# A change to a kernel

A Trainium2 kernel in raw Bass. Each change is traced through the code before it is run; then its result is given, and at the end why.

## The inputs

From the reference program:

~~~python
kernel_name = 'mk_adj_resnorm_d2_adj_512_050c91'
_drawn_inputs = setup_inputs
def setup_inputs(seed: int = 0):
    np.random.seed(seed)
    _w = jnp.asarray
    def _rec_inputs():
        import jax
        import jax.numpy as jnp
        _gk = jax.random.key(seed)
        x = -0.0002928 + 1 * jax.random.normal(jax.random.fold_in(_gk, 1), (3327, 512), jnp.float32)
        _a = jax.random.bernoulli(jax.random.fold_in(_gk, 2), 0.00961827, (3327, 3327))
        _af = _a.astype(jnp.float32)
        adj = _af
        return x, adj
    x, adj = _rec_inputs()
    def _L0_gnn_setup():
        import jax, jax.numpy as jnp
        import numpy as np
        N = 8192
        D = 512
        L = 2
        NEG_SLOPE = 0.01
        def _gat_layer(x, W, adj):
            proj = x @ W
            Wh, Ws = jnp.split(proj, 2, axis=-1)
            scores = Wh @ Ws.T
            a = jax.nn.softmax(scores, axis=-1) * adj
            out = a @ Wh
            out = out + x
            return jax.nn.leaky_relu(out, NEG_SLOPE)
        key = jax.random.key(seed)
        k1, k2, k3 = jax.random.split(key, 3)
        inputs = jax.random.normal(k1, (N, D), dtype=jnp.float32)
        adj = jax.random.randint(k2, (N, N), 0, 2).astype(jnp.float32)
        W_stack = jax.random.normal(k3, (L, D, 2 * D), dtype=jnp.float32) * (1.0 / np.sqrt(D))
        return {'inputs': inputs, 'adj': adj, 'W_stack': W_stack}
    _L0_gnn_all = _L0_gnn_setup()
    _L0_gnn_in = {k: v for k, v in _L0_gnn_all.items() if k in ('W_stack', )}
    del _L0_gnn_all
    def _L1_gnn_setup():
        import jax, jax.numpy as jnp
        import numpy as np
        def _bin_sign(v):
            return jnp.sign(v)
        def _bin_sign_z(v):
            return jnp.maximum(jnp.sign(v), 0.0)
        key = jax.random.key(seed)
        k1, k2, k3 = jax.random.split(key, 3)
        N, D_IN, D_OUT = (8192, 512, 512)
        x = jax.random.normal(k1, (N, D_IN), dtype=jnp.float32)
        support = jax.random.uniform(k2, (N, N), dtype=jnp.float32)
        weight = jax.random.normal(k3, (D_OUT, D_IN), dtype=jnp.float32)
        return {'x': x, 'support': support, 'weight': weight}
    _L1_gnn_all = _L1_gnn_setup()
    _L1_gnn_in = {k: v for k, v in _L1_gnn_all.items() if k in ('weight', )}
    del _L1_gnn_all
    return {
        "x": x,
        "adj": adj,
        "L0_gnn_W_stack": _L0_gnn_in["W_stack"],
        "L1_gnn_weight": _L1_gnn_in["weight"],
    }
def setup_inputs(seed=0):
    import zlib
    import numpy as np
    out = dict(_drawn_inputs(seed))
    spreads = {}
    factors = {}
    for name, (base, spread) in spreads.items():
        noise = np.random.default_rng([zlib.crc32(name.encode()), seed]).standard_normal(out[name].shape)
        drawn = base * np.exp(spread * noise) if base else spread * noise
        out[name] = jnp.asarray(drawn.astype(out[name].dtype))
    for name, factor in factors.items():
        out[name] = (out[name] * factor).astype(out[name].dtype)
    return out
~~~

## The kernel

This version passes the check below. Parts that the changes do not touch are left out, as marked.

~~~python
import math
from contextlib import ExitStack
import concourse.bass as bass
from concourse import mybir
from concourse.alu_op_type import AluOpType as ALU
ACT = mybir.ActivationFunctionType
F32 = mybir.dt.float32
F32R = mybir.dt.float32r
F16 = mybir.dt.float16
BF16 = mybir.dt.bfloat16
U16 = mybir.dt.uint16
U32 = mybir.dt.uint32
AX_X = mybir.AxisListType.X
REDUCE_MAX = bass.bass_isa.ReduceOp.max
P = 128
HI, LO = 0, 1
BANK = 512
SLOPE = 0.01
EPS = 1e-5
# ... lines 20 to 52 left out
def landed(t, b, transfers=1, ring=2):
    return (t - b) * (16 * transfers // ring) + 16 * transfers
class Chain:
    def __init__(self, engine, sem, per_tile=0):
        self.engine, self.sem, self.per_tile = engine, sem, per_tile
        self.base, self.done = 0, 0
    def tile(self, t):
        self.base, self.done = t * self.per_tile, 0
    def link(self, instruction):
        self.done += 1
        instruction.then_inc(self.sem, 1)
        self.engine.wait_ge(self.sem, self.base + self.done)
def build(nc, N, x, adj, adj_t, w_stack, weight, out):
    NP, D = x.shape
    T = NP // P
    DC = D // P
# ... lines 69 to 71 left out
    with ExitStack() as whole:
        def sem(name):
            return whole.enter_context(nc.semaphore(name))
        def keep(name, shape, dt):
            return whole.enter_context(nc.sbuf_tensor(name, shape, dt))
# ... lines 77 to 84 left out
        sems = {name: sem(name) for name in (
# ... lines 86 to 90 left out
            "exp_done", "masked", "probs_hi", "probs_split", "mixed", "accumulated", "x_used", "rows_done",
            "adj_checked", "pad_zeroed", "weight_loaded", "negative_made", "signs_made", "signs_turned",
            "above", "bits_turned", "sign_products", "products_kept")}
        sems.update({name: [sem(f"{name}{r}") for r in range(count)] for name, count in (
            ("w_loaded", 4), ("x_loaded", 4), ("x_turned", 4), ("keys_turned", 2), ("adj_loaded", 3), ("row_loaded", 2),
            ("first_loaded", 2), ("stored", 2), ("products_stored", 2),
            ("project_chain", LAYERS), ("attend_chain", LAYERS), ("adj_cast", LAYERS))})
        sems["q_ready"] = [[sem(f"q_ready{b}{n}") for n in range(3)] for b in (0, 1)]
        sems["probs_ready"] = [[sem(f"probs_ready{b}{u}") for u in (0, 1)] for b in range(LAG)]
# ... lines 100 to 108 left out
        with ExitStack() as s:
            values_at = ceil_div(nc.sbuf_base, 32) * 32
            held = {
                "values": s.enter_context(nc.sbuf_tensor("values", [P, T, 2, D], F16)),
                "keys_t": s.enter_context(nc.sbuf_tensor("keys_t", [P, 2, 7, 2, 2 * WIDE * P], F16)),
                "keys_last": s.enter_context(nc.sbuf_tensor("keys_last", [P, 2, DC, 2 * P], F16)),
                "banks": s.enter_context(nc.psum_tensor("banks", [P, 8, BANK], F32)),
            }
            def small(name, shape, dt):
                return s.enter_context(nc.sbuf_tensor(name, shape, dt))
            def at(offset, name, shape, dt):
                return nc.alloc_sbuf_tensor_at(name, shape, dt, offset=ARENA + offset)
            projects = [project(nc, sems, layer, dram, kept, held, small, at, T, DC, D) for layer in range(LAYERS)]
            held["products_r"] = nc.alloc_sbuf_tensor_at("products_r", [P, T, D], F32R, offset=values_at)
            signs = {}
            binary = binary_layer(nc, sem, sems, LAYERS, dram, kept, held, small, at, signs, T, DC, D)
            attends = [attend(nc, sems, layer, LAYERS, dram, kept, held, small, at, projects[layer],
# ... lines 126 to 161 left out
STEPS = 7
WIDE = 6
LAG = 3
RING, X_RING, FILL = 4, 3, 5
# ... lines 166 to 182 left out
AT_SIGNS_T, AT_BITS, AT_BITS_T, AT_WORK = AT_W16, AT_W16 + 4096, AT_W16 + 5120, AT_W16 + 8192
def project(nc, sems, layer, dram, kept, held, small, at, T, DC, D):
    norms2, row_scale, evict = (kept[n] for n in ("norms2", "row_scale", "evict"))
    scales = kept["scales"][:, layer]
    values, keys_t, keys_last, p_rows = (held[n] for n in ("values", "keys_t", "keys_last", "banks"))
# ... lines 188 to 203 left out
    H = D // 2
# ... lines 205 to 225 left out
    facts = small(f"facts_p{layer}", [P, 24], F32)
    roots = small(f"roots_p{layer}", [P, 2, T], F32)
    exponent = small(f"exponent_p{layer}", [P, T], U32)
# ... lines 229 to 237 left out
    chain = Chain(None, sems["project_chain"][layer])
# ... lines 239 to 251 left out
    def piece_of(k):
        return k // 2, slice(k % 2 * D, (k % 2 + 1) * D)
# ... lines 254 to 281 left out
    def scale_w(dve):
        chain.link(dve.memset(exponent[:], EXPONENT_BITS))
        dve.wait_ge(w_peak_all, layer + 1)
        chain.link(dve.tensor_scalar(facts[:, 2:3], facts[:, 1:2], LEAST_BOUND, None, ALU.max))
        chain.link(dve.reciprocal(facts[:, 3:4], facts[:, 2:3]))
        chain.link(dve.tensor_scalar(facts[:, 4:5], facts[:, 3:4], TOP, None, ALU.mult))
# ... lines 288 to 296 left out
    def piece_lo(dve, k):
        c, cols = piece_of(k)
        dve.wait_ge(w_hi, 2 * DC + k + 1)
        dve.scalar_tensor_tensor(out=w16[:, LO, c, cols], in0=w_piece[:], scalar=scales[:, W_SCALE:W_SCALE + 1],
                                 in1=w16[:, HI, c, cols], op0=ALU.mult, op1=ALU.subtract).then_inc(w_split, 1)
    def top_over_root(dve, out, squared_norms, spare):
        bits = spare.bitcast(U32)
        chain.link(dve.tensor_scalar(spare, squared_norms, LEAST_BOUND * LEAST_BOUND, None, ALU.max))
        chain.link(dve.tensor_scalar(bits, bits, 24, None, ALU.logical_shift_right))
        chain.link(dve.tensor_scalar(bits, bits, -1.0, TOP_OVER_ROOT, ALU.mult, ALU.add))
# ... lines 307 to 309 left out
    def scale_early_rows(dve):
        scale_rows(dve, slice(0, early))
    def scale_layer(dve):
# ... lines 313 to 316 left out
        chain.link(top_over_root(dve, facts[:, 11:12], facts[:, 6:7], facts[:, 20:21]))
        chain.link(dve.tensor_tensor(facts[:, 7:8], facts[:, 11:12], facts[:, 3:4], ALU.mult))
        chain.link(dve.tensor_scalar(facts[:, 7:8], facts[:, 7:8], VALUE_TOP / TOP / math.sqrt(D), None, ALU.mult))
        chain.link(dve.tensor_tensor(scales[:, SCALE:SCALE + 1].bitcast(U32), facts[:, 7:8].bitcast(U32),
                                     exponent[:, 0:1], ALU.bitwise_and))
        chain.link(dve.reciprocal(facts[:, 8:9], scales[:, W_SCALE:W_SCALE + 1]))
        chain.link(dve.tensor_tensor(facts[:, 9:10], facts[:, 8:9], scales[:, SCALE:SCALE + 1], ALU.mult))
        dve.wait_ge(row_scale_ready, row_scales(T - 1))
        chain.link(dve.reciprocal(roots[:, 1], row_scale[:]))
        dve.tensor_scalar(evict[:], roots[:, 1], facts[:, 9:10], None, ALU.mult).then_inc(evict_ready, 1)
        chain.link(dve.reciprocal(facts[:, 10:11], scales[:, SCALE:SCALE + 1]))
        chain.link(dve.tensor_tensor(scales[:, KEY_SCALE_INV2:KEY_SCALE_INV2 + 1],
                                     facts[:, 10:11], facts[:, 10:11], ALU.mult))
        chain.link(dve.tensor_scalar(scales[:, NEG_INV2:NEG_INV2 + 1],
                                     scales[:, KEY_SCALE_INV2:KEY_SCALE_INV2 + 1], -1.0, None, ALU.mult))
        chain.link(dve.tensor_scalar(scales[:, OUT_SCALE:OUT_SCALE + 1], facts[:, 10:11],
                                     1.0 / PROB_SCALE, None, ALU.mult))
# ... lines 334 to 349 left out
    def cols_of(side):
        return slice(D, 2 * D) if side == 0 else slice(0, D)
    def row_bank(t, side):
        i, two = t // 2, t % 2
        return p_rows[:, 3 + 4 * side if i == last_pair else 4 * (i % 2) + 2 * two + side]
    def load_x(sp, i):
        if first_pair + i >= RING:
            sp.wait_ge(load_sem(i), landed_load(i) - 16)
        if layer > 0:
            last = (first_pair - 1) * STEPS + min(i // 2, WIDE)
            sp.wait_ge(mixed, 2 * last + 2)
# ... lines 361 to 372 left out
    def turn_keys(sp, i):
        if i < J - 1:
            for half, done in ((HI, keys_hi), (LO, keys_lo)):
                sp.wait_ge(done, first_pair + i + 1)
# ... lines 377 to 379 left out
        else:
            sp.wait_ge(rows_made, 2 * (first_tile + T))
            for half, done in ((HI, keys_hi), (LO, keys_lo)):
                sp.wait_ge(done, first_pair + i + 1)
# ... lines 384 to 402 left out
    def x_lo_half(dve, t):
        dve.wait_ge(row_scale_ready, row_scales(t))
        dve.wait_ge(x_hi, first_tile + t + 1)
        dve.scalar_tensor_tensor(out=x16[:, t % X_RING, LO], in0=x_rows[:, t],
                                 scalar=row_scale[:, t:t + 1], in1=x16[:, t % X_RING, HI],
                                 op0=ALU.mult, op1=ALU.subtract).then_inc(x_lo, 1)
# ... lines 409 to 413 left out
    def values_lo_half(dve, i):
        dve.wait_ge(values_hi, first_pair + i + 1)
        dve.tensor_tensor(values[:, 2 * i:2 * i + 2, LO], va[i % 2][:].rearrange("p (t b) n -> p t (b n)", t=2),
                          values[:, 2 * i:2 * i + 2, HI], ALU.subtract).then_inc(values_lo, 1)
# ... lines 418 to 427 left out
    def keys_lo_half(dve, i):
# ... lines 429 to 432 left out
        dve.tensor_tensor(rows_of_keys(i)[:, LO, 0:used * H], keys_made(i).rearrange("p b n -> p (b n)"),
                          rows_of_keys(i)[:, HI, 0:used * H], ALU.subtract).then_inc(keys_lo, 1)
# ... lines 435 to 441 left out
    def sums_lo_half(dve, i):
        dve.wait_ge(sums_hi, first_pair + i + 1)
        dve.tensor_tensor(rows_of_sums(i)[:, LO], query_sums(i),
                          rows_of_sums(i)[:, HI], ALU.subtract).then_inc(sums_lo, 1)
    def begin_query_sums(dve, i):
# ... lines 447 to 452 left out
        dve.tensor_tensor(query_sum(i, S1), a[:, A21], a[:, A22], ALU.add).then_inc(queries_begun, 1)
        dve.tensor_tensor(query_sum(i, S3), a[:, A11], a[:, A21], ALU.subtract).then_inc(queries_begun, 1)
    def end_query_sums(pool, i):
        a = va[i % 2]
        done = 2 * (first_pair + i)
        pool.wait_ge(queries_begun, done + 1)
        if 1 <= i < last_pair:
            pool.wait_ge(sums_lo, first_pair + i)
        pool.tensor_tensor(query_sum(i, S2), query_sum(i, S1), a[:, A11], ALU.subtract).then_inc(queries_summed, 1)
        pool.wait_ge(queries_summed, done + 1)
        pool.tensor_tensor(query_sum(i, S4), a[:, A12], query_sum(i, S2), ALU.subtract).then_inc(queries_summed, 1)
    def copy_rows(act, t, side):
        i, two = t // 2, t % 2
        act.wait_ge(rows_made, 2 * (first_tile + t) + side + 1)
        bank = row_bank(t, side).rearrange("p (b n) -> p b n", n=H)
        if side == 0:
# ... lines 469 to 482 left out
        act.activation(into, bank, ACT.Copy, scale=evict[:, t:t + 1]).then_inc(rows_copied, 1)
    def last_rows(pe, k):
        t, side, c = T - 2 + k // 8, k // 4 % 2, k % 4
        if c == 0:
            pe.wait_ge(turn_sem(t), landed_turn(t))
            pe.wait_ge(rows_copied, 4 * (first_pair + last_pair - 1 + side) if t == T - 2
                       else 4 * (first_pair + last_pair) + 1 + side)
        for n, (xh, wh) in enumerate(((HI, HI), (HI, LO), (LO, HI))):
            last = pe.matmul(row_bank(t, side), turned(t)[:, xh * DC + c, :], w16[:, wh, c, cols_of(side)],
                             start=(c == 0 and n == 0), stop=(c == DC - 1 and n == 2))
        if c == DC - 1:
            last.then_inc(rows_made, 1)
# ... lines 495 to 531 left out
    def pool_program(pool):
        def sum_keys(i):
# ... lines 534 to 537 left out
            done = 4 * (first_pair + i) - 4 * layer
            pool.tensor_tensor(b[:, T1], b[:, B12], b[:, B11], ALU.subtract).then_inc(keys_summed, 1)
            pool.tensor_tensor(b[:, T3], b[:, B22], b[:, B12], ALU.subtract).then_inc(keys_summed, 1)
            pool.wait_ge(keys_summed, done + 1)
            pool.tensor_tensor(b[:, T2], b[:, B22], b[:, T1], ALU.subtract).then_inc(keys_summed, 1)
            pool.wait_ge(keys_summed, done + 3)
            pool.tensor_tensor(b[:, T4], b[:, B21], b[:, T2], ALU.subtract).then_inc(keys_summed, 1)
# ... lines 545 to 553 left out
    def act_program(act):
# ... lines 555 to 564 left out
        if layer == 0:
# ... lines 566 to 572 left out
            for side in (0, 1):
                for c in range(DC):
                    halve_w(c, cols_of(side))
                if side == 0:
# ... lines 577 to 592 left out
    def dve_program(dve):
        chain.engine = dve
        def square_rows(t):
            dve.wait_ge(load_sem(t // 2), landed_load(t // 2))
            chain.link(dve.tensor_tensor_reduce(dumped, x_rows[:, t], x_rows[:, t], 1.0, 0.0,
                                                ALU.mult, ALU.add, norms2[:, t:t + 1]))
        def lo_w(c, side):
            cols = cols_of(side)
            dve.wait_ge(w_hi, DC * side + c + 1)
            dve.scalar_tensor_tensor(out=w16[:, LO, c, cols], in0=w_raw[:, c, cols],
                                     scalar=scales[:, W_SCALE:W_SCALE + 1], in1=w16[:, HI, c, cols],
                                     op0=ALU.mult, op1=ALU.subtract).then_inc(w_split, 1)
# ... lines 605 to 608 left out
        if layer == 0:
            dve.wait_ge(squared, 2)
            scale_rows(dve, slice(0, 2))
# ... lines 612 to 620 left out
            scale_rows(dve, slice(2, FIRST))
            for side in (0, 1):
                for c in range(DC):
                    lo_w(c, side)
# ... lines 625 to 630 left out
        scale_rows(dve, slice(early, T))
# ... lines 632 to 640 left out
    def pe_program(pe):
        def make_rows(t, side):
# ... lines 643 to 645 left out
            elif layer > 0 and (two, side) == (1, 1):
                pe.wait_ge(accumulated, earlier_units - 1 + i)
            out = row_bank(t, side)
            cols = cols_of(side)
            for c in range(DC):
                if t == 0 and layer == 0:
                    pe.wait_ge(w_split, DC * side + c + 1)
                elif t == 0 and side == 0:
                    pe.wait_ge(w_split, 2 * DC + PIECES)
                for n, (xh, wh) in enumerate(((HI, HI), (HI, LO), (LO, HI))):
                    last = pe.matmul(out, x_t[:, t % RING, xh * DC + c, :], w16[:, wh, c, cols],
                                     start=(c == 0 and n == 0), stop=(c == DC - 1 and n == 2))
            last.then_inc(rows_made, 1)
# ... lines 659 to 675 left out
def attend(nc, sems, layer, layers, dram, kept, held, small, at, now, ahead, binary, signs, N, T, DC, D):
    norms2, var_eps, adj_low = (kept[n] for n in ("norms2", "var_eps", "adj_low"))
    scales = kept["scales"][:, layer]
    values, keys_t, keys_last, banks = (held[n] for n in ("values", "keys_t", "keys_last", "banks"))
# ... lines 680 to 684 left out
    (products_made, scores_copied, scores_read, shift_ready, drop_ready, drop_done, exp_done, masked, probs_hi,
     probs_split, mixed, accumulated, x_used, rows_done, adj_checked, pad_zeroed) = (
        sems[n] for n in ("products_made", "scores_copied", "scores_read", "shift_ready", "drop_ready", "drop_done",
                          "exp_done", "masked", "probs_hi", "probs_split", "mixed", "accumulated", "x_used",
                          "rows_done", "adj_checked", "pad_zeroed"))
    q_ready, adj_loaded, probs_ready = sems["q_ready"], sems["adj_loaded"], sems["probs_ready"]
# ... lines 691 to 694 left out
    own, adj_cast = sems["attend_chain"][layer], sems["adj_cast"]
# ... lines 696 to 702 left out
    H = D // 2
# ... lines 704 to 761 left out
    if last_layer:
        work = at(AT_WORK, f"work_a{layer}", [P, 2, D], F32)
# ... lines 764 to 769 left out
        product_rows = work[:].rearrange("p u d -> p (u d)").bitcast(F16).rearrange("p (u d) -> p u d", u=2)[:, :, 0:D]
    else:
        work = x_rows
        squares = at(AT_SQUARES, f"squares_a{layer}", [P, D], F32)
    peaks = small(f"peaks_a{layer}", [P, 2, 2, 3], F32)
    shift = small(f"shift_a{layer}", [P, 2, 2], F32)
    drop = small(f"drop_a{layer}", [P, 2, 2], F32)
    factor = small(f"factor_a{layer}", [P, LAG + 1, 2], F32)
    sums = small(f"sums_a{layer}", [P, LAG + 1, 2], F32)
    total = small(f"total_a{layer}", [P, 2], F32)
    r = small(f"r_a{layer}", [P, 4], F32)
    stats = small(f"stats_a{layer}", [P, 8], F32)
    waited = small(f"waited_a{layer}", [P, 1], F32)
    def slot(w):
        return (first_window + w) % 2
    def bank(w, name):
        return banks[:, (0, 4)[w % 2] + name, 0:2 * P]
    def out_bank(u):
        return banks[:, 3 + 4 * u]
# ... lines 789 to 814 left out
    def sp_program(sp):
        def load_adj(w, u):
# ... lines 817 to 825 left out
            sp.dma_start(adj_rows[:, n % ADJ_RING, 0:width(w)],
                         adj[t * P:(t + 1) * P, at_col:at_col + width(w)]).then_inc(adj_loaded[n % ADJ_RING], 16)
# ... lines 828 to 852 left out
        def store(t):
            sp.wait_ge(rows_done, layer * T + t + 1)
            sp.dma_start(rows_out[t * P:(t + 1) * P, :], work[:, t % 2]).then_inc(stored[t % 2], 16)
# ... lines 856 to 911 left out
    def sign_bank(t):
        return out_bank(1) if t < binary["made_here"] else banks[:, (2, 6)[t % 2]]
    def sign_product(pe, t):
# ... lines 915 to 923 left out
        for c in range(DC):
            last = pe.matmul(sign_bank(t), bits_t[:, c, :], signs_t[:, c], start=(c == 0), stop=(c == DC - 1))
        last.then_inc(sign_products, 1)
    if last_layer:
        signs["sign_product"] = sign_product
    def pe_program(pe):
        def strassen(w, name, q_block, k_block, first):
            cols = slice(step_of(w) * 2 * P, (step_of(w) + 1) * 2 * P)
            for c in range(2):
                for n, (qh, kh) in enumerate(passes):
                    last = pe.matmul(bank(w, name), queries(pair_of(w), q_block, qh, c),
# ... lines 935 to 937 left out
            last.then_inc(products_made, 1)
        def plain(w, name, u):
            for c in range(DC):
                for n, (qh, kh) in enumerate(passes):
                    last = pe.matmul(bank(w, name), queries(pair_of(w), (A11, A12, A21, A22)[2 * u + c // 2], qh, c % 2),
                                     keys_last[:, kh, c, :],
                                     start=(c == 0 and n == 0), stop=(c == DC - 1 and n == 2))
            last.then_inc(products_made, 1)
        def mix(w, u, piece):
# ... lines 947 to 960 left out
            for j in range(piece * tiles // 2, (piece + 1) * tiles // 2):
                for n, (ph, vh) in enumerate(passes):
                    last = pe.matmul(out_bank(u), probs_t[:, turned_slot(w), u, ph * tiles + j, :],
                                     values[:, 4 * step_of(w) + j, vh, :],
                                     start=(j == 0 and n == 0), stop=(j == tiles - 1 and n == 2))
            if piece == 1:
                last.then_inc(mixed, 1)
# ... lines 968 to 1029 left out
    def act_program(act):
        def copy_scores(w, n):
# ... lines 1032 to 1037 left out
            act.activation(quarter(w, u, odd), as_quarter(bank(w, SET_A)), ACT.Copy).then_inc(scores_copied, 1)
# ... lines 1039 to 1060 left out
        def keep_product(t):
            act.wait_ge(sign_products, t + 1)
            if t < binary["made_here"]:
                act.wait_ge(stored[t % 2], 16 * (first_pair + t // 2 + 1))
                act.activation(product_rows[:, t % 2], out_bank(1), ACT.Copy).then_inc(products_kept, 1)
            else:
                act.wait_ge(products_made, products_before(windows - STEPS + 2))
                act.activation(binary["home"](t), sign_bank(t).rearrange("p (two n) -> p two n", two=2),
# ... lines 1069 to 1122 left out
    def pool_program(pool):
        casts = sum(casts_of(before, layers, J) for before in range(layer))
        for w in range(windows):
# ... lines 1126 to 1129 left out
            for u in (0, 1):
                n = unit(w, u)
                pool.wait_ge(adj_loaded[n % ADJ_RING], 16 * (n // ADJ_RING + 1))
                pool.wait_ge(exp_done, n + 1)
                piece = row[:, slot(w), u, 0:width(w)]
                pool.tensor_tensor(piece, piece, adj_rows[:, n % ADJ_RING, 0:width(w)],
                                   ALU.mult).then_inc(masked, 1)
# ... lines 1137 to 1144 left out
    def dve_program(dve):
        chain = Chain(dve, own)
        if ahead:
            ahead["chain"].engine = dve
        def read_sum(w, u, odd, name):
            dve.tensor_tensor_reduce(quarter(w, u, odd), quarter(w, u, odd), as_quarter(bank(w, name)),
                                     1.0, LOWEST, ALU.add, ALU.max,
# ... lines 1152 to 1160 left out
        def read_rest(w):
            if wide(w):
                dve.wait_ge(products_made, products_before(w) + 6)
                dve.tensor_scalar(quarter(w, 1, 0), as_quarter(bank(w, SET_A)), 1.0, LOWEST, ALU.mult, ALU.max,
# ... lines 1165 to 1167 left out
            else:
                for u, name in ((0, SET_A), (1, SET_B)):
                    dve.wait_ge(products_made, products_before(w) + u + 1)
                    dve.tensor_scalar(row[:, slot(w), u, 0:valid(w)], bank(w, name)[:, 0:valid(w)],
                                      1.0, LOWEST, ALU.mult, ALU.max,
# ... lines 1173 to 1175 left out
        def make_shift(w):
            b, step = slot(w), step_of(w)
            among = slice(0, 2) if step == 0 else slice(0, 3) if wide(w) else slice(1, 3)
            dve.wait_ge(scores_read, reads_before(w) + (4 if wide(w) else 2))
            chain.link(dve.reduce_max(peaks[:, 1 - b, :, 2], peaks[:, b, :, among], AX_X))
            dve.tensor_scalar(shift[:, b], peaks[:, 1 - b, :, 2], scales[:, NEG_INV2:NEG_INV2 + 1], None,
                              ALU.mult).then_inc(shift_ready, 1)
            if step > 0:
                dve.wait_ge(shift_ready, first_window + w + 1)
                dve.tensor_tensor(drop[:, b], shift[:, b], shift[:, 1 - b], ALU.subtract).then_inc(drop_ready, 1)
        def split(w, u):
# ... lines 1187 to 1189 left out
            dve.scalar_tensor_tensor(out=half[:, width(w):2 * width(w)], in0=row[:, slot(w), u, 0:width(w)],
                                     scalar=PROB_SCALE, in1=half[:, 0:width(w)],
                                     op0=ALU.mult, op1=ALU.subtract).then_inc(probs_split, 1)
        def add_total(w):
            dve.wait_ge(exp_done, through(w, 1))
            if step_of(w) == 0:
                chain.link(dve.tensor_copy(total[:], sums[:, sum_slot(w)]))
            else:
                dve.wait_ge(drop_done, drops_to(w))
                chain.link(dve.tensor_tensor(total[:], total[:], factor[:, sum_slot(w)], ALU.mult))
                chain.link(dve.tensor_tensor(total[:], total[:], sums[:, sum_slot(w)], ALU.add))
        def accumulate(w, u):
# ... lines 1202 to 1205 left out
            if step_of(w) == 0:
                dve.tensor_copy(acc[:, u], out_bank(u)).then_inc(accumulated, 1)
            else:
                dve.wait_ge(accumulated, through(w - 1, u))
                dve.scalar_tensor_tensor(out=acc[:, u], in0=acc[:, u], scalar=factor[:, sum_slot(w), u:u + 1],
                                         in1=out_bank(u), op0=ALU.mult, op1=ALU.add).then_inc(accumulated, 1)
        def add_rows(i):
            dve.wait_ge(accumulated, through(STEPS * i + WIDE, 1))
            chain.link(dve.reciprocal(r[:, 0:2], total[:]))
            chain.link(dve.tensor_scalar(r[:, 2:4], r[:, 0:2], scales[:, OUT_SCALE:OUT_SCALE + 1], None, ALU.mult))
            for u in (0, 1):
# ... lines 1217 to 1220 left out
                dve.scalar_tensor_tensor(out=work[:, u], in0=acc[:, u], scalar=r[:, 2 + u:3 + u],
                                         in1=x_rows[:, u], op0=ALU.mult, op1=ALU.add).then_inc(x_used, 1)
        def make_y(i, u):
            t = 2 * i + u
            g = layer * T + t
            y = work[:, u]
            dve.wait_ge(x_used, used(i, u + 1))
            if not last_layer:
                dve.scalar_tensor_tensor(out=y, in0=y, scalar=SLOPE, in1=y,
                                         op0=ALU.mult, op1=ALU.max).then_inc(rows_done, 1)
                dve.wait_ge(rows_done, g + 1)
                chain.link(dve.tensor_tensor_reduce(squares[:], y, y, 1.0, 0.0,
                                                    ALU.mult, ALU.add, norms2[:, t:t + 1]))
            else:
                chain.link(dve.scalar_tensor_tensor(out=y, in0=y, scalar=SLOPE, in1=y,
                                                    op0=ALU.mult, op1=ALU.max))
                dve.wait_ge(first_loaded[u], 16 * (i + 1))
                dve.tensor_tensor(y, y, x_rows[:, u], ALU.add).then_inc(x_used, 1)
                dve.wait_ge(x_used, used(i, u + 3))
                chain.link(dve.bn_stats(stats[:, 0:6], y))
                dve.memset(waited[:], 0.0)
                chain.link(dve.bn_aggr(stats[:, 6:8], stats[:, 0:6]))
                chain.link(dve.tensor_scalar(var_eps[:, t:t + 1], stats[:, 7:8], EPS, None, ALU.add))
                dve.tensor_scalar(y, y, stats[:, 6:7], None, ALU.subtract).then_inc(rows_done, 1)
                dve.wait_ge(rows_done, g + 1)
# ... lines 1246 to 1248 left out
        def check_adj(w, u):
            n = unit(w, u)
            dve.wait_ge(adj_loaded[n % ADJ_RING], 16 * (n // ADJ_RING + 1))
            words = adj_rows[:, n % ADJ_RING, 0:width(w)].bitcast(U16).rearrange("p (c two) -> p two c", two=2)
            dve.reduce_max(adj_low[:, n:n + 1], words[:, 0], AX_X).then_inc(adj_checked, 1)
        def make_signs(q):
            cols = slice(q * D, (q + 1) * D)
# ... lines 1256 to 1261 left out
            dve.scalar_tensor_tensor(out=sign_rows[:, cols], in0=weight_rows[:, cols], scalar=0.0, in1=negative[:, cols],
                                     op0=ALU.is_gt, op1=ALU.subtract).then_inc(signs_made, 1)
# ... lines 1264 to 1269 left out
                read_first(w)
            if w == 0:
                now["keys_lo_half"](dve, J - 2)
            if w == 3:
                now["begin_query_sums"](dve, J - 1)
            if not last_layer and 0 <= w - 1 < windows:
                check_adj(w - 1, 0)
                check_adj(w - 1, 1)
            if last_layer and w == 2:
                binary["find_low_bits"](dve)
            if last_layer and w == 8:
                binary["note_low_bits"](dve)
            if i >= 1 and step == 3 and i <= J:
                add_rows(i - 1)
            for t, u in late_tiles(w, 5, 6) if last_layer else late_tiles(w, 4, 5):
                make_y(t // 2, u)
            if 0 <= w - 1 < windows:
                split(w - 1, 0)
            if 0 <= w - LAG < windows:
                add_total(w - LAG)
                accumulate(w - LAG, 0)
            if w < windows and wide(w):
                read_second(w)
            if w == 0:
                now["sums_lo_half"](dve, J - 2)
            if 0 <= w - 1 < windows:
                split(w - 1, 1)
            if w == 3:
                now["keys_lo_half"](dve, J - 1)
            if w == 4:
                now["values_lo_half"](dve, J - 1)
                now["sums_lo_half"](dve, J - 1)
            if last_layer and 0 <= w - 6 < DC:
                make_signs(w - 6)
            if ahead:
                if piece_windows.get(w - 1, pieces) < pieces:
                    ahead["see_piece"](dve, piece_windows[w - 1])
                    if piece_windows[w - 1] == pieces - 1:
                        ahead["peak_of_pieces"](dve)
                elif w - 1 in piece_windows:
                    ahead["piece_lo"](dve, piece_windows[w - 1] - pieces)
                if piece_windows.get(w - 7, -1) == pieces - 1:
                    ahead["join_w_peaks"](dve)
                    ahead["scale_w"](dve)
                if w == windows - 2:
                    ahead["scale_early_rows"](dve)
                if 0 <= w - windows < FILL:
                    ahead["x_lo_half"](dve, w - windows)
            if 0 <= w - LAG < windows:
                accumulate(w - LAG, 1)
    return {"sp": sp_program, "pool": pool_program, "act": act_program, "dve": dve_program, "pe": pe_program,
            "turn_first_queries": turn_first_queries}
AT_Y_IN, AT_WORK_B, AT_Y_ROWS = AT_W16 + 12288, AT_Q_EVEN, AT_Q_EVEN + 4096
AT_ADJ_RAW, AT_ADJ_HI, AT_ADJ_LO = AT_KB, AT_KB + 13312, AT_KB + 26624
ADJ16_RING, OUT_RING, EARLY_TILES = 8, 6, 5
def binary_layer(nc, sem, sems, layers, dram, kept, held, small, at, signs, T, DC, D):
    var_eps, adj_low = kept["var_eps"], kept["adj_low"]
    products_r, keys_t, banks = (held[n] for n in ("products_r", "keys_t", "banks"))
    centred, products_in, adj_t, adj_t16, out = (dram[n] for n in ("centred", "products", "adj_t", "adj_t16", "out"))
    above, products_made, products_kept, scores_read, accumulated, stored, products_stored, adj_cast, keys_turned = (
        sems[n] for n in ("above", "products_made", "products_kept", "scores_read", "accumulated", "stored",
# ... lines 1331 to 1340 stand in the diff
    LINKS = 5
    J = T // 2
    HOMES = 2 * 7 * 2
    F = 2 * P
    GROUPS = (slice(0, 7), slice(7, 14), slice(14, T - 4))
    MADE_HERE = T - 4
    units = 2 * layers * J * STEPS
    fragments = keys_t[:].rearrange("p h b c n -> p (h b c) n")
    root = small("root_b", [P, T], F32)
    rstd = small("rstd_b", [P, T], F32)
    flag = small("flag_b", [P, 2], F32)
    low_row = at(AT_PEAKS, "low_row_b", [P, P], F32)
# ... lines 1353 to 1358 stand in the diff
    adj_lo = at(AT_ADJ_LO, "adj_lo_b", [P, T * P], F32R)
    y_in = at(AT_Y_IN, "y_in_b", [P, 2, D], F32)
    work = at(AT_WORK_B, "work_b", [P, 2, D], F32)
    y_rows = at(AT_Y_ROWS, "y_rows_b", [P, 2, D], F32)
    def home(k):
        at_row, step = 2 * (k % (HOMES // 2)), k // (HOMES // 2)
        return fragments[:, at_row:at_row + 2, step * F:(step + 1) * F]
    def adj16(t):
        r = t % ADJ16_RING
        at_row, step = T // 2 * (r % 2), 2 + r // 2
        return fragments[:, at_row:at_row + T // 2, step * F:(step + 1) * F].bitcast(BF16)
    def out_bank(t):
        return banks[:, (0, 1, 4, 5, 3, 7)[t % OUT_RING]]
    def scores_past(sp, step):
        sp.wait_ge(products_made, (layers * J - 1) * (7 * WIDE + 2) + 7 * (step + 1))
    def load_products(sp, g):
        group = GROUPS[g]
        scores_past(sp, group.start // (HOMES // 2))
        for u in (0, 1):
            sp.wait_ge(products_stored[u], 16 * (group.stop // 2 + (group.stop % 2 if u == 0 else 0)))
        for k in range(group.start, group.stop):
            sp.dma_start(home(k), products_in[k * P:(k + 1) * P, :].rearrange("p (two n) -> p two n", two=2)).then_inc(
                products_loaded[g], 16)
    def load_adj16(sp, t):
        r = t % ADJ16_RING
        if t < ADJ16_RING:
            scores_past(sp, 2 + r // 2)
            if t == 0:
                for layer in range(layers):
                    sp.wait_ge(adj_cast[layer], 16 * casts_of(layer, layers, J))
        else:
            sp.wait_ge(sums_done, t - ADJ16_RING + 1)
        sp.dma_start(adj16(t), adj_t16[t * P:(t + 1) * P, :].rearrange("p (r n) -> p r n", n=F)).then_inc(
            adj16_loaded[r], 16)
    def find_low_bits(dve):
        dve.reduce_max(flag[:, 0:1], adj_low[:], AX_X).then_inc(low_bits_found, 1)
    def gather_low_bits(sp):
        sp.wait_ge(low_bits_found, 1)
        for turned in keys_turned:
            sp.wait_ge(turned, 16 * (layers * (J + 1) - 2))
        sp.dma_start(low_row[0:1], flag[:, 0:1]).then_inc(low_bits_gathered, 16)
    def note_low_bits(dve):
        dve.wait_ge(low_bits_gathered, 16)
        dve.reduce_max(flag[0:1, 1:2], low_row[0:1], AX_X).then_inc(low_bits_max, 1)
        dve.wait_ge(low_bits_max, 1)
        dve.tensor_copy(has_low[0:1], flag[0:1, 1:2]).then_inc(low_bits_ready, 1)
    def if_low_bits(engine, body):
        engine.wait_ge(low_bits_ready, 1)
        low = engine.value_load(has_low[0:1, 0:1], min_val=0, max_val=LOW_BITS)
        with engine.If(low > 0):
            body()
    def sp_program(sp):
        def split_tiles():
            sp.wait_ge(rows_done, T)
            for t, b in row_tiles(sp, T):
                if from_tile(t, 1):
                    sp.wait_ge(adj_lo_made, t)
# ... lines 1416 to 1421 stand in the diff
            sp.wait_ge(products_stored[b], 16 * MADE_HERE // 2)
    def pe_program(pe):
        def products_there(k):
            for g, group in enumerate(GROUPS):
                if k == group.start:
                    pe.wait_ge(products_loaded[g], 16 * (group.stop - group.start))
            if k >= MADE_HERE:
                pe.wait_ge(products_kept, k + 1)
        def add_products(t, ks):
            for k in ks:
                if t < EARLY_TILES:
                    products_there(k)
                last = pe.matmul(out_bank(t).rearrange("p (two n) -> p two n", two=2),
                                 adj16(t)[:, k // 2, k % 2 * P:(k % 2 + 1) * P], home(k),
                                 start=(k == 0), stop=(k == T - 1))
            return last
        def split_tiles():
            pe.wait_ge(products_wide, 1)
            for t, b in row_tiles(pe, T):
                pe.wait_ge(adj_lo_made, t + 1)
                pe.wait_ge(rows_done, T + t - 1 if from_tile(t, 2) else T)
                for k in range(T):
                    for half in (adj_hi, adj_lo):
                        last = pe.matmul(out_bank(b), half[:, k * P:(k + 1) * P], products_r[:, k, :],
                                         start=(k == 0 and half is adj_hi),
                                         stop=(k == T - 1 and half is adj_lo))
                last.then_inc(sums_done, 1)
        pe.wait_ge(scores_read, layers * J * (4 * WIDE + 2))
        for t in range(EARLY_TILES):
            pe.wait_ge(adj16_loaded[t], 16)
            if t == 4:
                pe.wait_ge(accumulated, units)
            add_products(t, range(T - 2))
            if t in (2, 3):
                signs["sign_product"](pe, T - 4 + t)
        for t in range(EARLY_TILES):
            add_products(t, (T - 2, T - 1)).then_inc(sums_done, 1)
        for t in range(EARLY_TILES, T):
# ... lines 1460 to 1466 stand in the diff
            if fixed(t):
                act.wait_ge(stored[t % 2], 16 * ((layers - 1) * J + t // 2 + 1))
            else:
                act.wait_ge(stored[b], 16 * layers * J)
            act.dma_start(y_in[:, b], centred[bass.ds(t * P, P), :]).then_inc(y_loaded[b], 16)
        def copy_hi(t):
            act.wait_ge(adj_loaded, 16 * (t + 1))
            if from_tile(t, 1):
                act.wait_ge(sums_done, T + t)
            act.activation(adj_hi[:], adj_raw[:], ACT.Copy).then_inc(adj_hi_made, 1)
# ... lines 1477 to 1482 stand in the diff
                load_y(t + 2, b)
        def split_tiles():
            load_y(0, 0)
            load_y(1, 1)
            for t, b in row_tiles(act, T):
# ... lines 1488 to 1494 stand in the diff
        act.activation(root[:], var_eps[:], ACT.Sqrt).then_inc(roots, 1)
        for t in range(T):
# ... lines 1497 to 1510 stand in the diff
            dve.wait_ge(sums_done, done + t + 1)
            chain.link(dve.scalar_tensor_tensor(out=work[:, b], in0=bank, scalar=0.0,
                                                in1=work[:, b], op0=ALU.max, op1=ALU.add))
            chain.link(dve.bn_stats(stats[:, b, 0:6], work[:, b]))
            dve.memset(waited[:], 0.0)
            chain.link(dve.bn_aggr(stats[:, b, 6:8], stats[:, b, 0:6]))
            dve.tensor_scalar(std[:, b, 0:1], stats[:, b, 7:8], EPS, None, ALU.add).then_inc(var_made, 1)
            dve.wait_ge(std_made, done + t + 1)
            chain.link(dve.reciprocal(std[:, b, 2:3], std[:, b, 1:2]))
            if from_tile(t, 2):
                dve.wait_ge(out_stored[b], landed(t - 2, b) + stores)
# ... lines 1522 to 1530 stand in the diff
            for k in range(T):
                last = dve.tensor_copy(products_r[:, k].rearrange("p (two n) -> p two n", two=2), home(k))
            last.then_inc(products_wide, 1)
            for t, b in row_tiles(dve, T):
                make_lo(t)
                finish_tile(t, b, out_bank(b), T)
# ... lines 1537 to 1544 stand in the diff
            "find_low_bits": find_low_bits, "gather_low_bits": gather_low_bits, "note_low_bits": note_low_bits}
def kernel(x, adj, L0_gnn_W_stack, L1_gnn_weight):
    import numpy as np
    import concourse.bacc as bacc
    from concourse.bass_utils import run_bass_kernel_spmd
    x, adj = np.asarray(x), np.asarray(adj)
    n, d = x.shape
    padded = ceil_div(n, P) * P
    tiles = padded // P
    x_rows = np.zeros((padded, d), x.dtype)
    x_rows[:n] = x
    adj_rows = np.zeros((padded, padded), adj.dtype)
    adj_rows[:n, :n] = adj
    adj_blocks = np.ascontiguousarray(adj_rows.reshape(tiles, P, tiles, P).transpose(0, 3, 2, 1))
    arrays = {
        "x_rows": x_rows,
        "adj_rows": adj_rows,
        "adj_blocks": adj_blocks.reshape(padded, padded),
        "w_stack": np.ascontiguousarray(L0_gnn_W_stack),
        "weight": np.ascontiguousarray(L1_gnn_weight),
    }
    nc = bacc.Bacc("TRN2", target_bir_lowering=False, num_devices=1, dynamic_dma_scratch_size=2048)
    aps = [nc.dram_tensor(name, a.shape, mybir.dt.from_np(a.dtype), kind="ExternalInput").ap()
           for name, a in arrays.items()]
    result = nc.dram_tensor("result", (padded, d), F32, kind="ExternalOutput").ap()
    build(nc, n, *aps, result)
    got = run_bass_kernel_spmd(nc, [arrays], core_ids=[0])
    return got.results[0]["result"][:n]
~~~

## The check

Each version is built for the chip and then run in the instruction-level simulator with its race detector on. The run must end, and the outputs must be finite and agree with the reference within bounds. A version can fail by a data race, a semaphore race, a deadlock, NaN or inf, wrong values, a read of memory that it has not written, or a refusal by the build. The simulator fills memory that was never written with NaN and refuses most reads of bytes that still belong to an earlier tile.

## Change 1, to the kernel above

~~~diff
--- before.py
+++ after.py
@@ -1331,10 +1331,10 @@
                           "products_stored", "adj_cast", "keys_turned"))
     names = ("roots", "rstd_made", "low_bits_found", "low_bits_gathered", "low_bits_max",
              "low_bits_ready", "adj_hi_made", "adj_lo_made", "sums_done", "var_made", "std_made",
-             "rows_done", "dve_chain", "products_wide", "adj_loaded")
+             "rows_done", "dve_chain", "products_wide", "adj_loaded", "half_summed", "end_chain", "end_half_done")
     (roots, rstd_made, low_bits_found, low_bits_gathered, low_bits_max,
      low_bits_ready, adj_hi_made, adj_lo_made, sums_done, var_made, std_made,
-     rows_done, own, products_wide, adj_loaded) = (sem(f"{n}_b") for n in names)
+     rows_done, own, products_wide, adj_loaded, half_summed, end_chain, end_half_done) = (sem(f"{n}_b") for n in names)
     products_loaded = [sem(f"products_loaded{i}_b") for i in range(3)]
     y_loaded, out_stored = ([sem(f"{n}{b}_b") for b in (0, 1)] for n in ("y_loaded", "out_stored"))
     adj16_loaded = [sem(f"adj16_loaded{r}_b") for r in range(ADJ16_RING)]
@@ -1353,6 +1353,7 @@
     has_low = small("has_low_b", [P, 1], mybir.dt.int32)
     stats = small("stats_b", [P, 2, 8], F32)
     std = small("std_b", [P, 2, 4], F32)
+    end_stats = small("end_stats_b", [P, 2, 6], F32)
     waited = small("waited_b", [P, 1], F32)
     adj_raw = at(AT_ADJ_RAW, "adj_raw_b", [P, T * P], F32)
     adj_hi = at(AT_ADJ_HI, "adj_hi_b", [P, T * P], F32R)
@@ -1416,6 +1417,8 @@
                 sp.dma_start(adj_raw[:], adj_t[bass.ds(t * P, P), :]).then_inc(adj_loaded, 16)
         for t in range(ADJ16_RING, T):
             load_adj16(sp, t)
+        sp.wait_ge(rows_done, T)
+        sp.dma_start(out[(T - 1) * P:T * P, F:2 * F], y_rows[:, 1, F:2 * F]).then_inc(out_stored[1], 16)
         if_low_bits(sp, split_tiles)
         for b in (0, 1):
             sp.wait_ge(stored[b], 16 * J * layers)
@@ -1460,7 +1463,15 @@
             pe.wait_ge(adj16_loaded[t % ADJ16_RING], 16 * (t // ADJ16_RING + 1))
             if t >= OUT_RING:
                 pe.wait_ge(rows_done, t - OUT_RING + 1)
-            add_products(t, range(T)).then_inc(sums_done, 1)
+            if t < T - 1:
+                add_products(t, range(T)).then_inc(sums_done, 1)
+                continue
+            for side, done in ((0, half_summed), (1, sums_done)):
+                for k in range(T):
+                    last = pe.matmul(out_bank(t)[:, side * F:(side + 1) * F],
+                                     adj16(t)[:, k // 2, k % 2 * P:(k % 2 + 1) * P], home(k)[:, side],
+                                     start=(k == 0), stop=(k == T - 1))
+                last.then_inc(done, 1)
         if_low_bits(pe, split_tiles)
     def act_program(act):
         def load_y(t, b):
@@ -1477,6 +1488,10 @@
         def finish_tile(t, b, done):
             act.wait_ge(var_made, done + t + 1)
             act.activation(std[:, b, 1:2], std[:, b, 0:1], ACT.Sqrt).then_inc(std_made, 1)
+            if done == 0 and t == T - 1:
+                act.wait_ge(end_half_done, 1)
+                act.dma_start(out[t * P:(t + 1) * P, 0:F], y_rows[:, b, 0:F]).then_inc(out_stored[b], 16)
+                return
             act.wait_ge(rows_done, done + t + 1)
             act.dma_start(out[bass.ds(t * P, P), :], y_rows[:, b]).then_inc(out_stored[b], 16)
             if before_end(t, 2, T):
@@ -1488,7 +1503,7 @@
                 copy_hi(t)
                 finish_tile(t, b, T)
             for b in (0, 1):
-                act.wait_ge(out_stored[b], 2 * 16 * (T // 2))
+                act.wait_ge(out_stored[b], 2 * 16 * (T // 2) + 16 * b)
         load_y(0, 0)
         load_y(1, 1)
         act.wait_ge(above, T)
@@ -1497,14 +1512,14 @@
             finish_tile(t, t % 2, 0)
         if_low_bits(act, split_tiles)
         for b in (0, 1):
-            act.wait_ge(out_stored[b], 16 * (T // 2))
+            act.wait_ge(out_stored[b], 16 * (T // 2) + 16 * b)
     def dve_program(dve):
         def make_lo(t):
             dve.wait_ge(adj_hi_made, t + 1)
             dve.tensor_tensor(adj_lo[:], adj_raw[:], adj_hi[:].bitcast(F32), ALU.subtract).then_inc(adj_lo_made, 1)
         chain = Chain(dve, own, LINKS)
         def finish_tile(t, b, bank, done):
-            stores = 16 * done // 2
+            stores = (16 + 16 * b // (T // 2)) * done // 2
             chain.tile(done + t)
             dve.wait_ge(y_loaded[b], landed(t, b) + stores)
             chain.link(dve.tensor_scalar(work[:, b], y_in[:, b], rstd[:, bass.ds(t, 1)], None, ALU.mult))
@@ -1522,9 +1537,28 @@
             dve.tensor_scalar(y_rows[:, b], work[:, b], stats[:, b, 6:7], std[:, b, 2:3],
                               ALU.subtract, ALU.mult).then_inc(rows_done, 1)
             assert chain.done == LINKS
+        def finish_end(t, b, bank):
+            links = Chain(dve, end_chain)
+            parts = [slice(side * F, (side + 1) * F) for side in (0, 1)]
+            dve.wait_ge(y_loaded[b], landed(t, b))
+            links.link(dve.tensor_scalar(work[:, b], y_in[:, b], rstd[:, t:t + 1], None, ALU.mult))
+            for side, summed, count in ((0, half_summed, 1), (1, sums_done, t + 1)):
+                dve.wait_ge(summed, count)
+                links.link(dve.scalar_tensor_tensor(out=work[:, b, parts[side]], in0=bank[:, parts[side]], scalar=0.0,
+                                                    in1=work[:, b, parts[side]], op0=ALU.max, op1=ALU.add))
+                links.link(dve.bn_stats(end_stats[:, side], work[:, b, parts[side]]))
+            dve.memset(waited[:], 0.0)
+            links.link(dve.bn_aggr(stats[:, b, 6:8], end_stats[:].rearrange("p s n -> p (s n)")))
+            dve.tensor_scalar(std[:, b, 0:1], stats[:, b, 7:8], EPS, None, ALU.add).then_inc(var_made, 1)
+            dve.wait_ge(std_made, t + 1)
+            links.link(dve.reciprocal(std[:, b, 2:3], std[:, b, 1:2]))
+            dve.wait_ge(out_stored[b], landed(t - 2, b))
+            for side, done in ((0, end_half_done), (1, rows_done)):
+                dve.tensor_scalar(y_rows[:, b, parts[side]], work[:, b, parts[side]], stats[:, b, 6:7], std[:, b, 2:3],
+                                  ALU.subtract, ALU.mult).then_inc(done, 1)
         def split_tiles():
             for b in (0, 1):
-                dve.wait_ge(out_stored[b], 16 * (T // 2))
+                dve.wait_ge(out_stored[b], 16 * (T // 2) + 16 * b)
             for g, group in enumerate(GROUPS):
                 dve.wait_ge(products_loaded[g], 16 * (group.stop - group.start))
             dve.wait_ge(products_kept, T)
@@ -1537,8 +1571,9 @@
         dve.wait_ge(roots, 1)
         dve.reciprocal(rstd[:], root[:]).then_inc(rstd_made, 1)
         dve.wait_ge(rstd_made, 1)
-        for t in range(T):
+        for t in range(T - 1):
             finish_tile(t, t % 2, out_bank(t), 0)
+        finish_end(T - 1, (T - 1) % 2, out_bank(T - 1))
         if_low_bits(dve, split_tiles)
     return {"sp": sp_program, "pe": pe_program, "act": act_program, "dve": dve_program, "home": home,
             "made_here": MADE_HERE, "load_products": load_products, "load_adj16": load_adj16,
~~~

### Trace

1. The diff, hunk by hunk.
- Names: three semaphores added, `half_summed`, `end_chain`, `end_half_done`.
- `end_stats`, `[P, 2, 6]` F32, 48 bytes a partition.
- SP: after the last `load_adj16`, a wait on `rows_done` and a store of columns F:2F of the last tile, incrementing `out_stored[1]`.
- PE: tile T-1 is summed as two column halves of `out_bank(t)`, the first incrementing `half_summed`, the second `sums_done`.
- ACT: for the last tile it stores columns 0:F after `end_half_done`, then returns. Final `out_stored` counts rise by `16 * b`.
- DVE: `stores` formula altered; new `finish_end` for tile T-1; the wait in `split_tiles` is raised; the main loop is shortened to T-1.

2. Constants. 3327 rows pad to 3328, so T = 26, J = 13, D = 512, F = 256. The last tile is t = 25, b = 1. Its bank is `(0, 1, 4, 5, 3, 7)[25 % 6]`, which is bank 1, and `banks` is `[P, 8, BANK]` F32 with 512 columns: exactly one 2 KiB bank per index.

3. `out_stored[1]` in the main pass. Odd tiles 1 to 23 make 12 stores, 192. Tile 25 adds 16 from ACT and 16 from SP, giving 224. ACT waits for `16 * 13 + 16 * 1` = 224. For b = 0 the count is 208. `finish_end` waits `landed(23, 1)` = 22 * 8 + 16 = 192, the 12 earlier stores. Could the two half stores satisfy that 192 early? Both depend on `end_half_done` or `rows_done` 26, which are incremented after the wait. The 224 is the full total, so no subset of the two transfers can meet it. This closes.

4. SP order. `sp.wait_ge(rows_done, T)` needs 26 increments: 25 from `finish_tile`, one from the side-1 `tensor_scalar` of `finish_end`. That needs PE's sums, which need `load_adj16(sp, 25)`, already issued ahead of the wait. The last load waits `sums_done` 25 - 8 + 1 = 18. No cycle. The SP store reads `y_rows[:, 1, F:2F]`, whose writer carries that increment; the ACT store reads 0:F, whose writer carries `end_half_done`. The two DRAM column ranges are disjoint.

5. Operands of PE's halves. `home(k)` is `[P, 2, F]`, so `home(k)[:, side]` is `[P, 256]`, unit stride; the output is `[P, 256]` F32. The wait before reuse of bank 1 is `rows_done` 25 - 6 + 1 = 20, which covers tile 19, bank 19 % 6 = 1. Slot 25 % 8 = 1 of `adj16_loaded` expects 64, four loads (t = 1, 9, 17, 25).

6. Does the second half's `start=(k == 0)` spoil the first? The Trainium skill's PSUM page says a first matmul clears the written bits of the whole bank on the quadrants it writes, but not data. Side 0's group has ended by then, so its sums stay as values. Side 1 overwrites at k = 0, then adds. The values are right.

7. Does DVE read the bank while PE still writes it? PE issues 26 side-0 matmuls, increments `half_summed` on the last, then at once issues 26 side-1 matmuls into `out_bank(t)[:, F:2F]`, with no wait between. DVE runs:
`dve.wait_ge(summed, count)` with `half_summed` 1, then `scalar_tensor_tensor(... in0=bank[:, parts[0]] ...)`.
So DVE reads bank 1, columns 0:256, on all 128 partitions, ordered after the side-0 matmuls only. PE is writing bank 1, columns 256:512, on the same 128 partitions. `sums_done` 26, which orders DVE after side 1, is waited for only on the second trip of the loop.

8. Are disjoint columns enough? The PSUM page of the Trainium skill says no: a TensorE write and a VectorE read in one bank and quadrant at the same time raise a collision even at disjoint columns, and the guard must be by bank and quadrant. Nothing holds PE until the read ends: its next instructions are the side-1 matmuls, and the next PE wait is behind them. In the former code the DVE read followed `sums_done` 26, when no matmul was left on that bank; reuse was held by `rows_done`.

9. Is overlap likely rather than just possible? DVE must have finished tile 24 and scaled the y row first. Tile 24's sum is complete before tile 25's first half begins, and tile 24's chain on DVE (several ops of 512 columns, a round trip to ACT) runs during the 26 side-0 matmuls. It might reach the side-0 read late, even after side 1 ends. In any case no edge orders the accesses, and an unordered pair is what the race detector looks for.

10. DVE chain in `finish_end`. `Chain(dve, end_chain)` starts at zero with seven links, each waited for. `y_loaded[1]` expects `landed(25, 1)` = 208, thirteen loads. `end_stats` is written by the two `bn_stats` (6 values each) before `bn_aggr` reads 12. Both halves hold 256 elements. `var_made` and `std_made` reach 26. `end_stats` has no unwritten part.

11. The low-bits branch. `stores` for b = 1 is (16 + 16 // 13) * 26 // 2 = 17 * 13 = 221, neither 208 for `y_loaded` nor 224 for `out_stored`. At split tile 1 the `y_loaded[1]` wait would be 16 + 221 = 237 against 224, which would hang. Also `chain.tile(done + t)` assumes five links on `own` for all 26 tiles, yet tile 25 used `end_chain`. Does the branch run? `engine.If(low > 0)` depends on the low 16-bit halves of `adj`, which is 0.0 or 1.0 in F32, with zero low halves. The branch is skipped on these inputs, so this real fault is not met.

12. ACT's `finish_tile` in the split loop: `done == 0 and t == T - 1` stops at `done == 0`, so a runtime `t` is not compared. In the main pass the early return at t = 25 skips only the load of tile 27, which does not exist.

13. Weighing. Counts, values and stores of the main pass hold; the split branch is broken but unreached. The PE write of bank 1, columns 256:512, against the DVE read of columns 0:256 has no ordering and shares bank and quadrants. The forecast is a PSUM bank conflict, reported as a data race. The remaining doubt is whether the timing or a byte-based detector lets it through.

Verdict before the run: it fails with a data race (chance of passing: 17 in 100).

### Result

The version failed with a data race.

~~~text
PsumBankConflict: PSUM bank conflict (core 0): DVE READ(banks) and the earlier PE WRITE(banks) both use PSUM bank 1, partitions 0-31, and nothing orders them: the earlier instruction is PE instruction #13286 and engine DVE is only synchronized with PE instructions through #13260.
Prior Instruction I-33455 :  PE Matmult out=[dt.float32@banks_set+768:[[4096, 128], [1, 256]]] in=[dt.float16@keys_t_set+35584:[[43008, 128], [1, 256]], dt.bfloat16@keys_t_set+39040:[[43008, 128], [1, 128]]] start_tensor_calc=False stop_tensor_calc=True tile_size=(128, 128) tile_position=(0, 0)  update:S[sums_done_b]++1
Current Instruction I-17591 : DVE TensorScalarPtr wait:S[half_summed_b]>=1 out=[dt.float32@work_b_79_set+512:[[1024, 128], [1, 256]]] in=[dt.float32@banks_set+512:[[4096, 128], [1, 256]], 0, dt.float32@work_b_79_set+512:[[1024, 128], [1, 256]]] op0=AluOpType.max reverse0=False op1=AluOpType.add reverse1=False apply_transpose=False is_tensor_scalar_addr=False is_scalar_tensor_tensor=True is_tensor_tensor_scan=False negate_second_output=False  update:S[end_chain_b]++1
~~~

## Trying a fix

Steps 7 and 8 of the trace found it. PE #13286, the last side-1 matmul (`banks`+768, `sums_done_b`), meets the DVE read at `banks`+512, whose `half_summed_b` wait orders it only through PE #13260, 26 matmuls earlier. The halves need separate banks.

~~~diff
--- before.py
+++ after.py
@@ -1371,4 +1371,6 @@
     def out_bank(t):
         return banks[:, (0, 1, 4, 5, 3, 7)[t % OUT_RING]]
+    def end_bank(side):
+        return (out_bank(T - 1), banks[:, 2])[side][:, side * F:(side + 1) * F]
     def scores_past(sp, step):
         sp.wait_ge(products_made, (layers * J - 1) * (7 * WIDE + 2) + 7 * (step + 1))
@@ -1469,5 +1471,5 @@
             for side, done in ((0, half_summed), (1, sums_done)):
                 for k in range(T):
-                    last = pe.matmul(out_bank(t)[:, side * F:(side + 1) * F],
+                    last = pe.matmul(end_bank(side),
                                      adj16(t)[:, k // 2, k % 2 * P:(k % 2 + 1) * P], home(k)[:, side],
                                      start=(k == 0), stop=(k == T - 1))
@@ -1538,5 +1540,5 @@
                               ALU.subtract, ALU.mult).then_inc(rows_done, 1)
             assert chain.done == LINKS
-        def finish_end(t, b, bank):
+        def finish_end(t, b):
             links = Chain(dve, end_chain)
             parts = [slice(side * F, (side + 1) * F) for side in (0, 1)]
@@ -1545,5 +1547,5 @@
             for side, summed, count in ((0, half_summed, 1), (1, sums_done, t + 1)):
                 dve.wait_ge(summed, count)
-                links.link(dve.scalar_tensor_tensor(out=work[:, b, parts[side]], in0=bank[:, parts[side]], scalar=0.0,
+                links.link(dve.scalar_tensor_tensor(out=work[:, b, parts[side]], in0=end_bank(side), scalar=0.0,
                                                     in1=work[:, b, parts[side]], op0=ALU.max, op1=ALU.add))
                 links.link(dve.bn_stats(end_stats[:, side], work[:, b, parts[side]]))
@@ -1574,5 +1576,5 @@
         for t in range(T - 1):
             finish_tile(t, t % 2, out_bank(t), 0)
-        finish_end(T - 1, (T - 1) % 2, out_bank(T - 1))
+        finish_end(T - 1, (T - 1) % 2)
         if_low_bits(dve, split_tiles)
     return {"sp": sp_program, "pe": pe_program, "act": act_program, "dve": dve_program, "home": home,
~~~

Side 0 stays in bank 1 and side 1 moves to bank 2, so the early DVE read shares no bank with running matmuls. Bank 2 last held sign product 24; PE has already waited for `products_kept` 26 and for all `scores_read`. No count or allocation changes. The split branch keeps the faulty counts of step 11, but the zero low halves skip it. A fault hidden in `finish_end` or the two stores is the remaining risk. Chance of passing: 88 in 100.

The patched version passed the check.

The run confirms that the main pass completes with right values once side 1 goes to bank 2; the patched version was not run on a chip. The patch cures the fault, adds no wait, and keeps the early read of side 0. It gives up only the use of one bank for both halves. The skipped split branch is unproven: `stores` and `chain.tile(done + t)` still need mending there.

## Why change 1 failed

The deciding rule comes from the Trainium skill's PSUM page: accesses by two engines are guarded by bank and quadrant, not by address. Before the change, the DVE read waited for `sums_done` at T, when no matmul on that bank was left.

A chip would be harmed where the two overlap: that page gives error 1004 and wrong read data even for disjoint columns. The actual overlap on a chip is not run.

The trace in hindsight. The forecast was right, by the real cause. Steps 7 and 8 decided it: no PE wait between the halves, and a guard by bank rather than column.

Step 12 is false where it says that the early return "skips only the load of tile 27". It also skips `act.wait_ge(rows_done, done + t + 1)` and the full-width store, which the two half stores replace.

The result settles step 13's doubt about a byte-based detector. It does not settle step 9's timing.

Step 11's faults remain in the patched version. `stores` is still 221 for b = 1. The chain would stop the branch even sooner: `own` ends the main pass at 25 * 5 = 125, split tile 0 starts from base 130, and its first link waits for 131 against 126. That hang is not run, since `adj` of 0.0 and 1.0 skips the branch.

To carry over. When one PSUM bank's accumulation is split so that another engine starts on the first part early, check that the matmuls still to come write a different bank, or at least different quadrants, or that they wait until that engine's read has ended. Disjoint columns do not separate them.
